# Token tower with windowed messages, decayed attention and top-two expert feed-forward

A Trainium2 kernel in raw Bass, and a series of changes to it. Each change is traced through the code, then its result is given.

Each engine runs its own instruction stream inside one block, and named semaphores carry every ordering between streams. PE, ACT, DVE and Pool first build per-position tables, with `tab_rest` as a two-slot exchange buffer, and gather them through `onehot` matmuls. Three rounds of windowed message passing follow on two halves of the chunks, interleaved so that half `x` works in banks `4 * x` to `4 * x + 3` while half `y` finishes its update. Eight quads of 128 chunks then go through decayed attention and a router, and an expert feed-forward with `w1_hi` and `w1_lo` closes the kernel. The large buffer `slab` is reused by these phases through overlapping views, while Pool splits the weights into high and low halves early in its stream.

## The inputs

The reference program's inputs, by name, type and shape:

~~~text
x: int32 [32, 256]
L0_tok_emb: float32 [64, 128]
L0_tok_pos: float32 [8, 128]
L0_tok_lw1: float32 [128, 256]
L0_tok_lb1: float32 [256]
L0_tok_lw2: float32 [256, 128]
L0_tok_lb2: float32 [128]
L0_tok_lln_g: float32 [128]
L0_tok_lln_b: float32 [128]
L0_tok_pool_w: float32 [128, 128]
L0_tok_pool_b: float32 [128]
L0_tok_msg_w1: float32 [256, 128]
L0_tok_msg_b1: float32 [128]
L0_tok_msg_w2: float32 [128, 128]
L0_tok_msg_b2: float32 [128]
L0_tok_upd_w1: float32 [256, 128]
L0_tok_upd_b1: float32 [128]
L0_tok_upd_w2: float32 [128, 128]
L0_tok_upd_b2: float32 [128]
L0_tok_mln_g: float32 [128]
L0_tok_mln_b: float32 [128]
L0_tok_bc_w: float32 [128, 128]
L0_tok_bc_b: float32 [128]
L0_tok_fln_g: float32 [128]
L0_tok_fln_b: float32 [128]
L0_tok_head_w: float32 [128, 64]
L0_attn_w_qkv: float32 [64, 192]
L0_attn_w_proj: float32 [64, 64]
L0_attn_b_proj: float32 [64]
L0_attn_slopes: float32 [8]
L0_ffn_Wr: float32 [64, 8]
L0_ffn_W1s: float32 [64, 256]
L0_ffn_b1s: float32 [256]
L0_ffn_W2s: float32 [256, 64]
L0_ffn_b2s: float32 [64]
L0_ffn_W1p: float32 [8, 64, 256]
L0_ffn_b1p: float32 [8, 256]
L0_ffn_W2p: float32 [8, 256, 64]
L0_ffn_b2p: float32 [8, 64]
~~~

## The kernel

This version passes the check below. Parts that the changes do not touch are left out, as marked.

~~~python
from contextlib import ExitStack
import concourse.bass as bass
from concourse import mybir
from concourse.alu_op_type import AluOpType as ALU
ACT = mybir.ActivationFunctionType
F32 = mybir.dt.float32
F16 = mybir.dt.float16
BF16 = mybir.dt.bfloat16
I32 = mybir.dt.int32
AX_X = mybir.AxisListType.X
P = 128
VOCAB, POS, DT, ROUNDS, WIN = 64, 8, 128, 3, 4
NB, SEQ = 32, 256
CPB = SEQ // POS
NCHUNK = NB * CPB
HALF = NCHUNK // 2
HB = HALF // CPB
D, H, DH = 64, 8, 8
CH = 128
F, E = 256, 8
NT1 = 2 * (E + 1)
EPS = 1e-5
WARM = 12
PER_QUAD = 47
POOL_PER_QUAD = 3
SW = 64.0
NQ = NCHUNK // P
QT = P * POS
TAB = DT + D
TABP = TAB + DT
C_ID, C_CEN, C_DIFF, C_CAUS, C_II, C_BLK = 0, 128, 256, 384, 512, 576
C_THR, C_LOW, C_COL, C_INV, C_NEGC, C_END = 640, 648, 712, 720, 752, 880
W_Q, W_K, W_V, W_KC, W_QC, W_P, W_R, W_END = 0, 256, 512, 576, 640, 704, 768, 776
T_L1, T_L2, T_MA, T_MB, T_M2, T_UA, T_UB, T_U2 = 0, 256, 512, 640, 768, 896, 1024, 1152
T_PW, T_BC, T_BCT, T_HW, T_END = 1280, 1408, 1536, 1664, 1728
(B_L1, B_L2, B_LG, B_LB, B_PB, B_M1, B_M2, B_U1, B_MG, B_MB, B_BC, B_FG, B_FB, B_END) = (
    0, 2, 3, 4, 5, 6, 7, 8, 9, 10, 11, 12, 13, 14)
class Steps:
    def __init__(self, eng, sem):
        self.eng, self.sem, self.origin, self.k = eng, sem, 0, 0
    def step(self, ins):
        ins.then_inc(self.sem, 1)
        self.k += 1
    def settle(self):
        self.eng.wait_ge(self.sem, self.origin + self.k)
    def enter(self, i, first, per):
        self.start = self.origin + self.k
        self.per = per
        self.origin, self.k = self.start + (i - first) * per, 0
    def leave(self, times):
        assert self.k == self.per, ("steps in the loop's body", self.k)
        self.origin, self.k = self.start + times * self.per, 0
def build(nc, ids, emb, pos, consts, towerw, towerb, updb2, attnw, bproj, slopes, w1, b1, w2, b2, out):
    mask_rows = nc.dram_tensor("mask_rows", [NQ, E * POS, P], F32).ap()
    out_v = out.rearrange("b (j c) d -> (b j) (c d)", c=POS)
    with ExitStack() as ctx:
        def sb(name, shape, dt=F32):
            return ctx.enter_context(nc.sbuf_tensor(name, shape, dt))
        PS = ctx.enter_context(nc.psum_tensor("PS", [P, 8, 512], F32))
        BANK_A, BANK_T, BANK_Q, BANK_O = 4, 5, 6, 7
        cst = sb("cst", [P, C_END])
        ident = cst[:, C_ID:C_ID + P]
        identb = sb("identb", [P, P], BF16)
        identh = sb("identh", [P, P], F16)
        pair_sum = sb("pair_sum", [P, D], F16)
        tw = sb("tw", [P, T_END])
        tb = sb("tb", [P, B_END])
        updb2_bc = sb("updb2_bc", [P, DT])
        bproj_bc = sb("bproj_bc", [P, D])
        slope_bc = sb("slope_bc", [P, H])
        slope_row = sb("slope_row", [P, H, DH])
        neg_slope = sb("neg_slope", [P, H])
        slope_col = sb("slope_col", [D, 1])
        wa = sb("wa", [P, W_END])
        wa_hi = sb("wa_hi", [P, W_END], F16)
        wa_lo = sb("wa_lo", [P, W_END], F16)
        w1_hi = sb("w1_hi", [P, NT1, P], F16)
        w1_lo = sb("w1_lo", [P, NT1, P], F16)
# ... lines 79 to 81 left out
        minus_half = sb("minus_half", [P, POS])
        slab2 = sb("slab2", [P, POS * NCHUNK // 2])
        onehot = slab2[:, :].bitcast(BF16).rearrange("p (c n) -> p c n", c=POS)
        embt = sb("embt", [P, DT])
        postab = sb("postab", [P, 4, DT])
        htab = sb("htab", [P, 4, DT])
        table = sb("table", [P, POS, TABP], BF16)
        table3 = sb("table3", [P, POS, TABP], BF16)
        bcparts = sb("bcparts", [P, 3, NQ, TAB], BF16)
        rt = sb("rt", [P, TAB])
        bx = sb("bx", [P, TAB])
        gh = sb("gh", [P, D])
        fb_bc = sb("fb_bc", [P, P])
        hb = sb("hb", [P, D])
        hT = sb("hT", [P, 2, HALF])
        slab = sb("slab", [P, 10240])
        w1_raw = slab[:, 10240 - NT1 * P:10240]
        pre = slab[:, 0:2 * (WIN + 1) * HALF].rearrange("p (f d n) -> p f d n", f=2, d=WIN + 1)
        slab3 = sb("slab3", [P, 12 * HALF])
        def part3(k, n, dt=F32):
            x = slab3[:, k * HALF:(k + n) * HALF]
            return x if dt is F32 else x.bitcast(dt)
        lnT, g1 = part3(0, 1), part3(1, 2).rearrange("p (f n) -> p f n", f=2)
        xt = part3(3, 1).rearrange("p (t n) -> p t n", t=4)
        locd = part3(4, 2).rearrange("p (c k v) -> p c k v", c=POS, k=2)
        locdb = part3(6, 2).rearrange("p (c k v) -> p c k v", c=POS, k=2)
        tab_top = sb("tab_top", [P, 2, TABP], BF16)
        tab_rest = slab[:, 2 * (WIN + 1) * HALF:2 * (WIN + 1) * HALF + 2 * TABP].rearrange("p (k n) -> p k n", k=2)
        a_sb = part3(8, 2).rearrange("p (f n) -> p f n", f=2)
        msum = part3(10, 2).rearrange("p (f n) -> p f n", f=2)
        agg_sb = a_sb
        gu_sb = msum
        rtok = lnT.rearrange("p (t n) -> p t n", t=4), g1[:, 0, :].rearrange("p (t n) -> p t n", t=4)
        bc_rest = slab[:, 0:NQ * TAB // 2]
        ids_stage = slab[:, 0:4 * NCHUNK].bitcast(I32).rearrange("p (k n) -> p k n", k=2)
        psT16 = PS[:, BANK_T, :].bitcast(F16)
        GR = 6
        gring = slab[:, 0:GR * QT].rearrange("p (s n) -> p s n", s=GR)
        mb = slab[:, GR * QT:GR * QT + 4 * QT].rearrange("p (s n) -> p s n", s=4)
        h_res = sb("h_res", [P, NQ * POS * D])
        xs1 = sb("xs1", [P, QT], F16)
        xs2 = sb("xs2", [P, NQ * QT], F16)
        u_sb = part3(3, 1).rearrange("p (c n) -> p c n", c=POS)
        xn = part3(1, 1).rearrange("p (c n) -> p c n", c=POS)
        xhl = part3(4, 1, F16).rearrange("p (c n) -> p c n", c=POS)
        xn2 = part3(2, 1).rearrange("p (c n) -> p c n", c=POS)
        xhl2 = part3(5, 1, F16).rearrange("p (c n) -> p c n", c=POS)
        q32 = slab[:, 4 * QT:5 * QT].bitcast(F16).rearrange("p (g n) -> p g n", g=2)
        k32 = slab[:, 5 * QT:6 * QT].bitcast(F16).rearrange("p (g n) -> p g n", g=2)
        qk_hi = sb("qk_hi", [P, 4, 512], F16)
        vx = sb("vx", [P, POS, 2, 160])
        vdec = sb("vdec", [P, 4, D])
        ktok = sb("ktok", [P, 4, D])
        sbd = sb("sbd", [P, 4, D])
        qdec = sb("qdec", [P, 4, CH])
        probs = slab[:, 0:4 * QT].rearrange("p (s j n) -> p s j n", s=2, j=4)
        decay = sb("decay", [P, 4, 2, CH])
        kdec = sb("kdec", [P, D])
        dec = sb("dec", [D, CH])
        ostk = part3(8, 1, F16)
        st = {n: sb(f"st_{n}", [P, POS, 6]) for n in ("t", "u", "f", "a", "c")}
        stx = {n: sb(f"stx_{n}", [P, 6, POS]) for n in ("t", "u", "f", "a", "c")}
# ... lines 144 to 151 left out
        mtok = sb("mtok", [P, P])
        top_row = sb("top_row", [P, P])
        updb1_all = sb("updb1_all", [P, 1])
        mT = sb("mT", [D, P])
# ... lines 156 to 160 left out
        SEMS = {}
        def s(name):
            if name not in SEMS:
                SEMS[name] = ctx.enter_context(nc.semaphore(name))
            return SEMS[name]
        block = ctx.enter_context(nc.Block())
        @block.sync
        def _(sp):
# ... lines 169 to 176 left out
            for k in range(4):
                if k >= 2:
                    sp.wait_ge(s("onehot_ready"), k - 1)
                sp.dma_start(ids_stage[:, k % 2, :],
                             ids[2 * k * NCHUNK:2 * (k + 1) * NCHUNK].partition_broadcast(P)
                             ).then_inc(s(f"ld_ids{k}"), 16)
            sp.dma_start(updb2_bc[:, :], updb2.partition_broadcast(P)).then_inc(s("ld_rows"), 16)
            sp.dma_start(bproj_bc[:, :], bproj.partition_broadcast(P)).then_inc(s("ld_rows"), 16)
            sp.dma_start(w2_sb[:, :, :], w2.rearrange("p (t n) -> p t n", t=NT1)).then_inc(s("ld_ffn"), 16)
# ... lines 186 to 208 left out
        def _(pe):
            def mm(o, lhsT, rhs, start=True, stop=True):
                return nc.tensor.matmul(o, lhsT, rhs, start=start, stop=stop, skip_group_check=True)
            pe.wait_ge(s("xt_ready"), 4)
            for k in range(4):
                i = nc.tensor.transpose(PS[:, 0, k * P:(k + 1) * P], xt[:, k, :], ident)
            i.then_inc(s("xtT"), 1)
            pe.wait_ge(s("ld_tow"), 32)
# ... lines 217 to 222 left out
            for k in range(4):
                i = mm(PS[:, 3, k * P:(k + 1) * P], htab[:, k, :], ident, start=False, stop=True)
            i.then_inc(s("mlp2"), 1)
            pe.wait_ge(s("gh_ready"), 1)
            mm(PS[:, 4, 0:D], cst[:, C_CEN:C_CEN + P], gh[:, :]).then_inc(s("ghc"), 1)
            pe.wait_ge(s("rt_ready"), 1)
            mm(PS[:, 4, 192:193], tw[:, T_UB:T_UB + P], tb[:, B_M2:B_M2 + 1])
            mm(PS[:, 4, 64:64 + D], fb_bc[:, :], tw[:, T_HW:T_HW + D]).then_inc(s("hb_mm"), 1)
            pe.wait_ge(s("hb_ready"), 1)
            mm(PS[:, 4, 128:128 + D], tw[:, T_BCT:T_BCT + P], rt[:, DT:TAB]).then_inc(s("bx_mm"), 1)
            pe.wait_ge(s("locb_ready"), 1)
            pe.wait_ge(s("onehot_ready"), 4)
            pe.wait_ge(s("bx_ready"), 1)
            for c in range(POS + 2):
                if c >= 2:
                    pe.wait_ge(s("tab_ready"), c - 1)
                    pe.wait_ge(s("tab_mid"), c - 1)
                if c < POS:
                    mm(PS[:, 5 + c % 2, 0:TAB], locdb[:, c, :, :], rt[:, :])
                    mm(PS[:, 5 + c % 2, TAB:TABP], locd[:, c, :, :], tw[:, T_PW:T_PW + P]).then_inc(s("tab_mm"), 1)
                if c >= 2:
                    b = c - 2
                    for f in range(2):
                        oh = onehot[:, b, f * HALF:(f + 1) * HALF]
                        mm(PS[:, 4 * f, :], table[:, b, TAB:TABP], oh, start=b == 0, stop=False)
                        i = mm(PS[:, 4 * f, :], table3[:, b, TAB:TABP], oh, start=False, stop=b == POS - 1)
                        if b == POS - 1:
                            i.then_inc(s("summ"), 1)
            def t_first(f, k):
                pe.wait_ge(s(f"h_ready{f}"), k)
                mm(PS[:, 4 * f + 1, :], tw[:, T_MB:T_MB + P], hT[:, f, :])
                mm(PS[:, 4 * f, :], tw[:, T_MA:T_MA + P], hT[:, f, :]).then_inc(s(f"t_ab{f}"), 1)
            def keep_warm(bank, n):
                for _ in range(n):
                    mm(PS[:, bank, :], identb[:, :], onehot[:, 0, 0:HALF])
            t_first(0, 1)
            pe.wait_ge(s("top_ready"), 1)
            pe.wait_ge(s("ld_rows"), 32)
            for w in range(2 * ROUNDS + 1):
                x, y, rx, ry = w % 2, (w + 1) % 2, w // 2, (w - 1) // 2
                if w >= 1:
                    pe.wait_ge(s(f"t_gu{y}"), ry + 1)
                    for t in range(4):
                        i = mm(PS[:, 4 * y, t * P:(t + 1) * P], gu_sb[:, y, t * P:(t + 1) * P],
                               tw[:, T_U2:T_U2 + P], start=False, stop=True)
                    i.then_inc(s(f"t_r{y}"), 1)
                if w < 2 * ROUNDS:
                    if w == 1:
                        pe.wait_ge(s("h_ready1"), 1)
                    mm(PS[:, 4 * x + 3, :], tw[:, T_UA:T_UA + P], hT[:, x, :], start=True, stop=False)
                if w >= 1:
                    keep_warm(4 * y + 3, WARM)
                    pe.wait_ge(s(f"t_xc{y}"), 4 * ry + 4)
                    for t in range(4):
                        i = nc.tensor.transpose(PS[:, 4 * y + 1, t * P:(t + 1) * P], rtok[y][:, t, :], ident)
                    i.then_inc(s(f"t_T{y}"), 1)
                if w + 1 < 2 * ROUNDS:
                    t_first(y, (w + 1) // 2 + 1)
                if w < 2 * ROUNDS:
                    pe.wait_ge(s(f"t_sum{x}"), rx + 1)
                    mm(PS[:, 4 * x + 2, :], tw[:, T_M2:T_M2 + P], msum[:, x, :]).then_inc(s(f"t_agg{x}"), 1)
                    pe.wait_ge(s(f"t_a{x}"), rx + 1)
                    mm(PS[:, 4 * x, :], top_row[:, :],
                       updb2_bc[:, :].rearrange("p (o n) -> p o n", o=1).broadcast_to([P, 4, DT]), start=True, stop=False)
                    for t in range(4):
                        mm(PS[:, 4 * x, t * P:(t + 1) * P], hT[:, x, t * P:(t + 1) * P], ident, start=False, stop=False)
                    pe.wait_ge(s(f"t_aggs{x}"), rx + 1)
                    mm(PS[:, 4 * x + 3, :], tw[:, T_UB:T_UB + P], agg_sb[:, x, :], start=False, stop=True
                       ).then_inc(s(f"t_u{x}"), 1)
            for f in range(2):
                pe.wait_ge(s(f"h_ready{f}"), ROUNDS + 1)
                for q in range(4 * f, 4 * f + 4):
                    o = PS[:, q // 2, (q % 2) * TAB:(q % 2 + 1) * TAB]
                    i = mm(o, hT[:, q // 4, (q % 4) * P:(q % 4 + 1) * P], bx[:, :])
                i.then_inc(s("bc_mm"), 1)
            def a_rows(q, pair, free):
                bank = BANK_A if pair % 2 == 0 else BANK_Q
                if pair >= 2:
                    pe.wait_ge(s("a_ucopy"), q * 4 + pair - 1)
                elif free is not None:
                    pe.wait_ge(s(free[0]), free[1])
                for c in (2 * pair, 2 * pair + 1):
                    o = PS[:, bank, (c % 2) * TAB:(c % 2 + 1) * TAB]
                    oh = onehot[:, c:c + 1, bass.ds(q * P, P)]
                    for part in range(3):
                        mm(o, identb[:, :], bcparts[:, part:part + 1, bass.ds(q, 1), :], start=part == 0, stop=False)
                    mm(o, oh, table[:, c, 0:TAB], start=False, stop=False)
                    i = mm(o, oh, table3[:, c, 0:TAB], start=False, stop=True)
                i.then_inc(s("a_mm"), 1)
            def a_transposes(q):
                pe.wait_ge(s("a_lo"), q + 1)
                pe.wait_ge(s("a_hi"), q + 1)
                for c in range(POS):
                    i = nc.tensor.transpose(psT16[:, c * P:(c + 1) * P], xhl[:, c, :], identh[:, :])
                i.then_inc(s("a_T"), 1)
            def c_transposes(q):
                pe.wait_ge(s("c_lo"), q + 1)
                pe.wait_ge(s("c_hi"), q + 1)
                for c in range(POS):
                    i = nc.tensor.transpose(psT16[:, c * P:(c + 1) * P], xhl2[:, c, :], identh[:, :])
                i.then_inc(s("c_T"), 1)
            def c_router(q):
                pe.wait_ge(s("xs2_ready"), q + 1)
                for c in range(POS):
                    x = xs2[:, bass.ds(q * QT + c * P, P)]
                    o = PS[:, BANK_T, c * E:(c + 1) * E]
                    mm(o, x, wa_hi[:, W_R:W_R + E], start=True, stop=False)
                    i = mm(o, x, wa_lo[:, W_R:W_R + E], start=False, stop=True)
                i.then_inc(s("r_mm"), 1)
            def c_mask_transpose(q):
                pe.wait_ge(s("m_ready"), q + 1)
                nc.tensor.transpose(PS[:, BANK_T, 0:P], mtok[:, :], ident).then_inc(s("m_T"), 1)
            def b_queries_keys(q, uses):
                for u in uses:
# ... lines 337 to 341 left out
                    x = xs1[:, half * 512:(half + 1) * 512]
                    mm(PS[:, u % 4, :], wa_hi[:, w + g * P:w + (g + 1) * P], x, start=True, stop=False)
                    mm(PS[:, u % 4, :], wa_lo[:, w + g * P:w + (g + 1) * P], x, start=False, stop=True
                       ).then_inc(s("qk_mm"), 1)
            def b_values(q):
                pe.wait_ge(s("a_ucopy"), q * 4 + 8 if not isinstance(q, int) else min(q * 4 + 8, 4 * NQ))
                for n in range(8):
                    o = PS[:, BANK_Q, n * D:(n + 1) * D]
                    x = xs1[:, n * CH:(n + 1) * CH]
                    mm(o, x, wa_hi[:, W_V:W_V + D], start=True, stop=False)
                    i = mm(o, x, wa_lo[:, W_V:W_V + D], start=False, stop=True)
                i.then_inc(s("v_mm"), 1)
                for b in range(4):
                    o = PS[:, BANK_A, b * D:(b + 1) * D]
                    x = xs1[:, 2 * b * CH:(2 * b + 1) * CH]
                    mm(o, x, wa_hi[:, W_KC:W_KC + D], start=True, stop=False)
                    i = mm(o, x, wa_lo[:, W_KC:W_KC + D], start=False, stop=True)
                i.then_inc(s("ktok_mm"), 1)
            def b_chunk_queries(q):
                x = xs1[:, :].rearrange("p (b a n) -> p b a n", b=4, a=2)[:, :, 1, :]
                mm(PS[0:D, BANK_T, :], wa_hi[:, W_QC:W_QC + D], x, start=True, stop=False)
                mm(PS[0:D, BANK_T, :], wa_lo[:, W_QC:W_QC + D], x, start=False, stop=True).then_inc(s("qc_mm"), 1)
            def b_state(q):
                pe.wait_ge(s("ktok_ready"), q + 1)
                pe.wait_ge(s("vdec_ready"), q + 1)
                for b in range(4):
                    i = mm(PS[0:D, BANK_A, 256 + b * D:256 + (b + 1) * D], ktok[:, b, :], vdec[:, b, :])
                i.then_inc(s("kv_mm"), 1)
# ... lines 370 to 396 left out
            def b_project(q):
                pe.wait_ge(s("olo_ready"), q * 2 + 2)
                for c in range(POS):
                    o = PS[:, BANK_O, c * D:(c + 1) * D]
                    x = ostk[:, c:QT:POS]
                    mm(o, x, wa_hi[:, W_P:W_P + D], start=True, stop=False)
                    i = mm(o, x, wa_lo[:, W_P:W_P + D], start=False, stop=True)
                i.then_inc(s("proj_mm"), 1)
            def quad(q, has_n, has_a, has_c):
# ... lines 406 to 451 left out
            a_transposes(0)
            pe.wait_ge(s("wa_ready"), 1)
            pe.wait_ge(s("zero_ready"), 5)
            pe.wait_ge(s("xs1_ready"), 1)
# ... lines 456 to 464 left out
            def l1(q, t):
                if not isinstance(q, int) or q > 0 or t >= 2:
                    pe.wait_ge(s("gelu_done"), q * NT1 + t - 1)
                for w, first in ((w1_hi, True), (w1_lo, False)):
                    for half in range(2):
                        i = mm(PS[:, 2 * (t % 2) + half, :], w[:, t, :],
                               xs2[:, bass.ds(q * QT + half * 512, 512)], start=first, stop=not first)
                i.then_inc(s("l1_done"), 1)
# ... lines 473 to 489 left out
            def fold(q):
                pe.wait_ge(s("ylo_ready"), q + 1)
                for c in range(POS):
                    o = PS[:, BANK_Q, c * D:(c + 1) * D]
                    mm(o, y_hi[:, c * P:(c + 1) * P], pair_sum[:, :], start=True, stop=False)
                    i = mm(o, y_lo[:, c * P:(c + 1) * P], pair_sum[:, :], start=False, stop=True)
                i.then_inc(s("f_mm"), 1)
# ... lines 497 to 540 left out
        def _(act):
            def a(o, i, f=ACT.Identity, **kw):
                return nc.scalar.activation(o, i, f, **kw)
            act.dma_start(cst[:, :], consts).then_inc(s("ld_cst"), 16)
            act.dma_start(slope_bc[:, :], slopes.partition_broadcast(P)).then_inc(s("ld_slope"), 16)
            act.dma_start(slope_col[:, :], bass.AP(tensor=slopes.tensor, offset=slopes.offset,
                                                   ap=[[1, H], [0, DH], [1, 1]])).then_inc(s("ld_slope"), 16)
            act.dma_start(wa[:, :], attnw).then_inc(s("ld_attn"), 16)
            act.dma_start(w1_raw, w1).then_inc(s("ld_w1"), 16)
            act.wait_ge(s("slope_ready"), 2)
# ... lines 551 to 563 left out
            a(locd[:, :, :, :], PS[:, 3, :].rearrange("p (c o v) -> p c o v", o=1, v=VOCAB)
              .broadcast_to([P, POS, 2, VOCAB]), bias=tb[:, B_L2:B_L2 + 1]).then_inc(s("loc_ready"), 1)
            act.wait_ge(s("ghc"), 1)
            a(rt[:, DT:TAB], PS[:, 4, 0:D]).then_inc(s("rt_ready"), 1)
            act.wait_ge(s("hb_mm"), 1)
            a(updb1_all[:, :], PS[:, 4, 192:193], bias=tb[:, B_U1:B_U1 + 1]).then_inc(s("updb1_ready"), 1)
            a(hb[:, :], PS[:, 4, 64:64 + D]).then_inc(s("hb_ready"), 1)
            act.wait_ge(s("bx_mm"), 1)
            a(bx[:, DT:TAB], PS[:, 4, 128:128 + D]).then_inc(s("bx_ready"), 1)
            for c in range(POS):
                act.wait_ge(s("tab_mm"), c + 1)
                if c >= 2:
                    act.wait_ge(s("tab_mid"), c - 1)
                a(tab_top[:, c % 2, :], PS[:, 5 + c % 2, 0:TABP], ACT.Copy).then_inc(s("tab_hi"), 1)
            for f in range(2):
                act.wait_ge(s("summ"), f + 1)
# ... lines 580 to 582 left out
            for w in range(2 * ROUNDS + 1):
                x, y, rx, ry = w % 2, (w + 1) % 2, w // 2, (w - 1) // 2
                if w < 2 * ROUNDS:
                    act.wait_ge(s(f"t_ab{x}"), rx + 1)
                    a(a_sb[:, x, :], PS[:, 4 * x, :], bias=tb[:, B_M1:B_M1 + 1]).then_inc(s(f"t_a{x}"), 1)
                if w >= 1:
                    act.wait_ge(s(f"t_u{y}"), ry + 1)
                    a(gu_sb[:, y, :], PS[:, 4 * y + 3, :], ACT.Gelu, bias=updb1_all[:, :]).then_inc(s(f"t_gu{y}"), 1)
                if w < 2 * ROUNDS:
                    for d in range(WIN + 1):
                        act.wait_ge(s(f"t_pre{x}"), 5 * rx + d + 1)
                        v = pre[:, x, d, :].rearrange("p (b n) -> p b n", b=HB)[:, :, d:CPB]
                        a(v, v, ACT.Gelu).then_inc(s(f"t_g{x}"), 1)
# ... lines 596 to 603 left out
            def a_copies(q, pairs):
                for c2 in pairs:
                    act.wait_ge(s("a_stat"), q * 4 + c2 + 1)
                    if c2 == 0 and (not isinstance(q, int) or q > 0):
                        act.wait_ge(s("a_u_used"), q)
                    src = PS[:, BANK_A if c2 % 2 == 0 else BANK_Q, 0:2 * TAB].rearrange("p (c n) -> p c n", c=2)[:, :, DT:TAB]
                    a(u_sb[:, 2 * c2:2 * c2 + 2, :], src, ACT.Copy).then_inc(s("a_ucopy"), 1)
            def a_high(q):
                act.wait_ge(s("a_xn"), q + 1)
                if not isinstance(q, int) or q > 0:
                    act.wait_ge(s("a_T"), q)
                a(xhl[:, :, 0:D], xn[:, :, :], ACT.Copy).then_inc(s("a_hi"), 1)
            def a_evacuate(q):
                act.wait_ge(s("a_T"), q + 1)
                if not isinstance(q, int) or q > 0:
                    act.wait_ge(s("qc_mm"), q)
                    act.wait_ge(s("ktok_mm"), q)
                a(xs1[:, :].rearrange("p (n c) -> p c n", c=POS), psT16.rearrange("p (c n) -> p c n", c=POS),
                  ACT.Copy).then_inc(s("xs1_ready"), 1)
            def c_high(q):
                act.wait_ge(s("c_xn"), q + 1)
                if not isinstance(q, int) or q > 0:
                    act.wait_ge(s("c_T"), q)
                a(xhl2[:, :, 0:D], xn2[:, :, :], ACT.Copy).then_inc(s("c_hi"), 1)
            def c_evacuate(q):
                act.wait_ge(s("c_T"), q + 1)
                a(xs2[:, bass.ds(q * QT, QT)], psT16, ACT.Copy).then_inc(s("xs2_ready"), 1)
            def c_exp(q):
                act.wait_ge(s("r_log"), q + 1)
                a(rexp[:, :, :], rlog[:, :, :], ACT.Exp, scale=1.0 / SW).then_inc(s("r_exp"), 1)
            def c_mask_copy(q):
                act.wait_ge(s("m_T"), q + 1)
                if not isinstance(q, int) or q > 0:
                    act.wait_ge(s("m_stored"), q * 16)
                a(mT[:, :], PS[0:D, BANK_T, 0:P], ACT.Copy).then_inc(s("mT_ready"), 1)
            def b_high(q, uses):
                for u in uses:
                    act.wait_ge(s("qk_mm"), q * 8 + u + 1)
                    if not isinstance(q, int) or q > 0 or u >= 4:
                        act.wait_ge(s("qk_split"), q * 8 + u - 3)
                    a(qk_hi[:, u % 4, :], PS[:, u % 4, :], ACT.Copy).then_inc(s("qk_hi_ready"), 1)
# ... lines 645 to 701 left out
            def y_high(q):
                act.wait_ge(s("y_acc"), q + 1)
                if not isinstance(q, int) or q > 0:
                    act.wait_ge(s("f_mm"), q)
                a(y_hi[:, :], yacc[:, :], ACT.Copy).then_inc(s("yhi_ready"), 1)
            def store(q):
                act.wait_ge(s("f_used"), q + 1)
                act.dma_start(out_v[bass.ds(q * P, P), :], obuf[:, :]).then_inc(s("out_done"), 16)
            def gelu(q, t):
                act.wait_ge(s("l1_done"), q * NT1 + t + 1)
                if not isinstance(q, int) or 9 * q + t // 2 - 2 > 0:
                    act.wait_ge(s("l2_done"), q * 9 + t // 2 - 2)
                a(gring[:, t % GR, :], PS[:, 2 * (t % 2):2 * (t % 2) + 2, :], ACT.Gelu,
                  bias=b1_sb[:, t:t + 1], scale=1.0 / SW).then_inc(s("gelu_done"), 1)
            def ffn(q, first, has_fold):
                for t in range(first, NT1):
                    gelu(q, t)
                    if t == 2 and has_fold:
                        y_high(q - 1)
                    if t == 8 and has_fold:
                        store(q - 1)
# ... lines 723 to 739 left out
        def _(dve):
# ... lines 741 to 757 left out
            dve.wait_ge(s("ld_cst"), 16)
            v.tensor_copy(identb[:, :], ident).then_inc(s("identb_ready"), 1)
            v.tensor_copy(identh[:, :], ident).then_inc(s("identb_ready"), 1)
            dve.wait_ge(s("ld_slope"), 32)
            v.tensor_copy(slope_row[:, :, :], slope_bc[:, :].rearrange("p (h o) -> p h o", o=1)
                          .broadcast_to([P, H, DH])).then_inc(s("slope_ready"), 1)
            v.tensor_scalar(neg_slope[:, :], slope_bc[:, :], -1.0, None, ALU.mult).then_inc(s("slope_ready"), 1)
            v.tensor_copy(rt[:, 0:DT], ident).then_inc(s("rt_id"), 1)
            v.tensor_copy(pair_sum[:, :], cst[:, C_II:C_II + D]).then_inc(s("zero_ready"), 1)
            dve.wait_ge(s("ld_emb"), 64)
# ... lines 768 to 791 left out
            for c in range(POS):
# ... lines 793 to 796 left out
                if c >= 2:
                    dve.wait_ge(s("tab_ready"), c - 1)
                tt(tab_rest[:, c % 2, :], acc, top, ALU.subtract).then_inc(s("tab_mid"), 1)
            dve.wait_ge(s("decay_raw"), 8)
            tt(decay[:, :, :, :].rearrange("p j g c -> p (j g) c"), decay[:, :, :, :].rearrange("p j g c -> p (j g) c"),
# ... lines 802 to 806 left out
            def seqs(x):
                return x.rearrange("p (b n) -> p b n", b=HB)
# ... lines 809 to 811 left out
            def messages(f, r, lags):
                for d in lags:
                    if d == 0:
                        dve.wait_ge(s(f"t_a{f}"), r + 1)
                    tt(seqs(pre[:, f, d, :])[:, :, d:CPB], seqs(PS[:, 4 * f + 1, :])[:, :, 0:CPB - d],
                       seqs(a_sb[:, f, :])[:, :, d:CPB], ALU.add).then_inc(s(f"t_pre{f}"), 1)
# ... lines 818 to 862 left out
            def bc_d(x, width):
                return x.rearrange("p (c o) -> p c o", o=1).broadcast_to([P, POS, width])
            def a_stats(q, pairs):
                for c2 in pairs:
                    dve.wait_ge(s("a_mm"), q * 4 + c2 + 1)
                    for c in (2 * c2, 2 * c2 + 1):
                        bank = BANK_A if c2 % 2 == 0 else BANK_Q
                        i = v.bn_stats(st["f"][:, c, :], PS[:, bank, (c % 2) * TAB:(c % 2) * TAB + DT])
                        if c % 2 == 0:
                            ch.step(i)
                    i.then_inc(s("a_stat"), 1)
                if pairs[-1] == 3:
                    dve.wait_ge(s("a_stat"), q * 4 + 4)
                    if not isinstance(q, int) or q > 0:
                        dve.wait_ge(s("rstd_f"), q)
                    stats_tail(8, "f", DT)
            def a_hidden_stats(q):
                dve.wait_ge(s("a_h"), q + 1)
                for c in (1, 2, 3, 4, 5, 6, 7, 0):
                    ch.step(v.bn_stats(st["a"][:, c, :], h_res[:, bass.ds(q * POS * D + c * D, D)]))
                ch.settle()
                stats_tail(8, "a", D)
            def c_stats(q):
                if not isinstance(q, int) or q >= 0:
                    dve.wait_ge(s("h2_done"), q + 1)
                for c in (1, 2, 3, 4, 5, 6, 7, 0):
                    ch.step(v.bn_stats(st["c"][:, c, :], h_res[:, bass.ds(q * POS * D + c * D, D)]))
                ch.settle()
                stats_tail(8, "c", D)
            def c_logits(q):
                dve.wait_ge(s("r_mm"), q + 1)
                ps = PS[:, BANK_T, 0:POS * E].rearrange("p (c e) -> p c e", c=POS)
                ch.step(v.tensor_reduce(rmax[:, 0, :], ps, op=ALU.max, axis=AX_X))
                ch.settle()
                tt(rlog[:, :, :], ps, bc_d(rmax[:, 0, :], E), ALU.subtract).then_inc(s("r_log"), 1)
            def c_top2(q):
# ... lines 899 to 904 left out
                ch.settle()
                wj = rw[:, :, :].rearrange("p c (o j) -> p c o j", o=1).broadcast_to([P, POS, E, E])
                we = rw[:, :, :].rearrange("p c (e o) -> p c e o", o=1).broadcast_to([P, POS, E, E])
                tt(rge[:, :, :, :], wj, we, ALU.is_ge).then_inc(s("r_ge"), 1)
            def c_top2_rest(q):
                dve.wait_ge(s("r_df"), q + 1)
                ch.step(v.tensor_reduce(rank[:, :, :], rdf[:, :, :, :], op=ALU.add, axis=AX_X))
                ch.settle()
                thr = cst[:, C_THR:C_THR + E].rearrange("p (o n) -> p o n", o=1).broadcast_to([P, POS, E])
                ch.step(tt(rank[:, :, :], rank[:, :, :], thr, ALU.is_lt))
                ch.settle()
# ... lines 916 to 935 left out
            def b_decayed_values(q):
                dve.wait_ge(s("vx_ready"), q * 2 + 2)
                if not isinstance(q, int) or q > 0:
                    dve.wait_ge(s("kv_mm"), q)
                pv = PS[:, BANK_Q, :].rearrange("p (b a n) -> p b a n", b=4, a=2)[:, :, 0, :]
                tt(vdec[:, :, :], pv, kdec[:, :].rearrange("p (o n) -> p o n", o=1).broadcast_to([P, 4, D]),
                   ALU.mult).then_inc(s("vdec_ready"), 1)
            def b_decayed_queries(q):
                dve.wait_ge(s("qc_mm"), q + 1)
                if not isinstance(q, int) or q > 0:
                    dve.wait_ge(s("pv_done"), q * 4)
                tt(qdec[0:D, :, :], PS[0:D, BANK_T, :].rearrange("p (b n) -> p b n", b=4),
                   dec[:, :].rearrange("p (o n) -> p o n", o=1).broadcast_to([D, 4, CH]), ALU.mult
                   ).then_inc(s("qdec_ready"), 1)
            def b_masked_state(q):
                dve.wait_ge(s("kv_mm"), q + 1)
                tt(sbd[0:D, :, :], PS[0:D, BANK_A, 256:512].rearrange("p (b n) -> p b n", b=4),
                   cst[0:D, C_BLK:C_BLK + D].rearrange("p (o n) -> p o n", o=1).broadcast_to([D, 4, D]), ALU.mult
                   ).then_inc(s("sbd_ready"), 1)
            def b_mask(q, n):
                b = n // 2
                for j in (2 * (n % 2), 2 * (n % 2) + 1):
# ... lines 958 to 960 left out
                    tt(probs[:, b % 2, j, :].rearrange("p (a n) -> p a n", a=2),
                       PS[:, j, :].rearrange("p (a n) -> p a n", a=2),
                       decay[:, j, :, :].rearrange("p (o g) c -> p o (g c)", o=1).broadcast_to([P, 2, 2 * CH]),
                       ALU.mult).then_inc(s("mask_done"), 1)
            def b_output_low(q):
                for k in range(2):
                    dve.wait_ge(s("ohi_ready"), q * 2 + k + 1)
                    hi = ostk[0:D, :].rearrange("p (b a n) -> p b a n", b=4, a=2)[:, :, k, :]
                    lo = ostk[D:P, :].rearrange("p (b a n) -> p b a n", b=4, a=2)[:, :, k, :]
                    tt(lo, PS[64 * k:64 * k + 64, BANK_O, :].rearrange("p (b n) -> p b n", b=4), hi, ALU.subtract
                       ).then_inc(s("olo_ready"), 1)
            def b_residual(q):
                hq = h_res[:, bass.ds(q * POS * D, POS * D)]
                dve.wait_ge(s("proj_mm"), q + 1)
                dve.wait_ge(s("h_bias"), q + 1)
                v.scalar_tensor_tensor(hq, PS[:, BANK_O, :], SW ** -2, hq, ALU.mult, ALU.add
                                       ).then_inc(s("h2_done"), 1)
# ... lines 978 to 1040 left out
            def y_low(q):
                dve.wait_ge(s("yhi_ready"), q + 1)
                if not isinstance(q, int) or q > 0:
                    dve.wait_ge(s("f_mm"), q)
                tt(y_lo[:, :], yacc[:, :], y_hi[:, :], ALU.subtract).then_inc(s("ylo_ready"), 1)
            def finish(q):
                dve.wait_ge(s("f_mm"), q + 1)
                if not isinstance(q, int) or q > 0:
                    dve.wait_ge(s("out_done"), q * 16)
                tt(obuf[:, :], PS[:, BANK_Q, :], h_res[:, bass.ds(q * POS * D, POS * D)], ALU.add).then_inc(s("f_used"), 1)
# ... lines 1051 to 1057 left out
                    use_unit(q, unit)
                v.tensor_copy(rmax[:, 0, :], rmax[:, 0, :]).then_inc(s("y_acc"), 1)
            dve.wait_ge(s("ld_ffn"), 48)
            ffn(0, False)
            with dve.Fori(1, NQ) as q:
                ffn(q, True)
            y_low(NQ - 1)
            finish(NQ - 1)
        @block.gpsimd
        def _(pool):
            g = nc.gpsimd
            chp = Steps(pool, s("pool_step"))
            g.memset(minus_half[:, :], -0.5).then_inc(s("half_ready"), 1)
            pool.wait_ge(s("half_ready"), 1)
            g.memset(table3[:, :, :], 0.0).then_inc(s("table3_zero"), 1)
            pool.wait_ge(s("table3_zero"), 1)
            def power(key, count, n=POS):
                pool.wait_ge(s("stats_" + key), count)
                g.tensor_tensor(rstd[key][:, 0:n], stx[key][:, 4, 0:n], minus_half[:, 0:n], ALU.pow
                                ).then_inc(s("rstd_" + key), 1)
            power("t", 1, 4)
            def split(raw, hi, lo, ready):
                chp.step(g.tensor_scalar(raw, raw, SW, 0.0, ALU.mult, ALU.add))
                chp.settle()
                chp.step(g.tensor_copy(hi, raw))
                chp.settle()
                g.tensor_tensor(lo, raw, hi, ALU.subtract).then_inc(s(ready), 1)
            pool.wait_ge(s("ld_attn"), 16)
            split(wa[:, :], wa_hi[:, :], wa_lo[:, :], "wa_ready")
            g.memset(vx[:, :, :, :], 0.0).then_inc(s("zero_ready"), 1)
            g.memset(mtok[:, :], 0.0).then_inc(s("zero_ready"), 1)
            g.memset(sbd[:, :, :], 0.0).then_inc(s("zero_ready"), 1)
            chp.step(g.memset(top_row[:, :], 0.0))
            chp.settle()
            g.memset(top_row[0:1, :], 1.0).then_inc(s("top_ready"), 1)
            pool.wait_ge(s("top_ready"), 1)
            g.memset(qdec[64:128, :, :], 0.0).then_inc(s("zero_ready"), 1)
            pool.wait_ge(s("zero_ready"), 5)
            for c in range(POS):
                pool.wait_ge(s("tab_mid"), c + 1)
                g.tensor_tensor(table3[64:128, c, :], tab_rest[64:128, c % 2, :], table[64:128, c, :], ALU.subtract
                                ).then_inc(s("tab_ready"), 1)
            pool.wait_ge(s("tab_ready"), POS)
            pool.wait_ge(s("ld_w1"), 16)
            split(w1_raw.rearrange("p (t n) -> p t n", t=NT1), w1_hi[:, :, :], w1_lo[:, :, :], "w1_ready")
            for r in range(ROUNDS):
                power("t", r + 2, 4)
                power("u", r + 1, 4)
            def bc_d(x, width):
                return x.rearrange("p (c o) -> p c o", o=1).broadcast_to([P, POS, width])
            def bc_row(x):
                return x.rearrange("p (o n) -> p o n", o=1).broadcast_to([P, POS, D])
            def h_rows(q):
                return h_res[:, bass.ds(q * POS * D, POS * D)].rearrange("p (c n) -> p c n", c=POS)
            def a_hidden(q):
                power("f", q + 1)
                pool.wait_ge(s("rstd_f"), q + 1)
                pool.wait_ge(s("a_ucopy"), q * 4 + 4)
                g.tensor_tensor(xn[:, :, :], u_sb[:, :, :], bc_d(rstd["f"][:, :], D), ALU.mult
                                ).then_inc(s("a_u_used"), 1)
                pool.wait_ge(s("a_u_used"), q + 1)
                g.tensor_tensor(h_rows(q), xn[:, :, :], bc_row(hb[:, :]), ALU.add).then_inc(s("a_h"), 1)
            def normalize(q, key, x, x_hl):
                power(key, q + 1)
                chp.step(g.tensor_tensor(x[:, :, :], h_rows(q), bc_d(stx[key][:, 5, :], D), ALU.subtract))
                chp.settle()
                pool.wait_ge(s("rstd_" + key), q + 1)
                g.tensor_tensor(x[:, :, :], x[:, :, :], bc_d(rstd[key][:, :], D), ALU.mult
                                ).then_inc(s(key + "_xn"), 1)
                if key == "a":
                    g.tensor_tensor(h_rows(q), h_rows(q), bc_row(bproj_bc[:, :]), ALU.add).then_inc(s("h_bias"), 1)
                pool.wait_ge(s(key + "_xn"), q + 1)
                pool.wait_ge(s(key + "_hi"), q + 1)
                g.tensor_tensor(x_hl[:, :, D:2 * D], x[:, :, :], x_hl[:, :, 0:D], ALU.subtract
                                ).then_inc(s(key + "_lo"), 1)
            def c_ranks(q):
                low = cst[:, C_LOW:C_LOW + E * E].rearrange("p (o n) -> p o n", o=1).broadcast_to([P, POS, E * E])
                flat = rge[:, :, :, :].rearrange("p c e j -> p c (e j)")
                pool.wait_ge(s("r_ge"), q + 1)
                chp.step(g.tensor_tensor(flat, flat, low, ALU.mult))
                chp.settle()
                g.tensor_tensor(rdf[:, :, :, :], rge[:, :, :, :], rge[:, :, :, :].rearrange("p c e j -> p c j e"),
                                ALU.subtract).then_inc(s("r_df"), 1)
            def quad(q, has_n, has_a, has_c):
# ... lines 1142 to 1147 left out
                if has_c:
                    c_ranks(q - 1)
            pool.wait_ge(s("hb_ready"), 1)
            pool.wait_ge(s("ld_rows"), 32)
            a_hidden(0)
            normalize(0, "a", xn, xhl)
            a_hidden(1)
            quad(0, True, True, False)
            with pool.Fori(1, NQ - 2) as q:
                chp.enter(q, 1, POOL_PER_QUAD)
                quad(q, True, True, True)
# ... lines 1159 to 1163 left out
_INS = ["ids", "emb", "pos", "consts", "towerw", "towerb", "updb2", "attnw", "bproj", "slopes", "w1", "b1", "w2", "b2"]
def shape_constants():
    import numpy as np
    c = np.zeros((P, C_END), np.float32)
    c[:, C_ID:C_ID + P] = np.eye(P)
    c[:, C_CEN:C_CEN + P] = np.eye(P) - 1.0 / DT
    e, t = np.arange(CH)[:, None], np.arange(CH)[None, :]
    c[:, C_DIFF:C_DIFF + CH] = np.maximum(t - e, 0)
# ... lines 1172 to 1183 left out
    c[:, C_COL + 4] = -1.0 * (CH - p)
    c[:, C_INV:C_INV + CPB] = 1.0 / np.minimum(np.arange(CPB) + 1, WIN + 1)
    c[:, C_NEGC:C_NEGC + CH] = -np.arange(CH)
    return c
def laid_out(inputs):
# ... lines 1189 to 1193 left out
    def tiles(x, n):
        return np.concatenate([x[P * i:P * (i + 1)] for i in range(n)], axis=1)
    def col(x):
        return x.reshape(-1, P).T
    def slots(x):
        return np.repeat(x.reshape(D, H, 1, DH), 4, axis=2).reshape(D, H * 4 * DH)
# ... lines 1200 to 1212 left out
    arrays = {
        "ids": a["x"].reshape(NCHUNK, POS).T.reshape(-1),
        "emb": t["emb"], "pos": t["pos"], "consts": shape_constants(),
        "towerw": np.concatenate([t["lw1"], tiles(t["lw2"], 2), tiles(t["msg_w1"], 2), t["msg_w2"],
# ... lines 1217 to 1228 left out
def kernel(**inputs):
# ... lines 1230 to 1234 left out
    for name in _INS:
        args[name] = nc.dram_tensor(f"in_{name}", arrays[name].shape, mybir.dt.from_np(arrays[name].dtype),
                                    kind="ExternalInput").ap()
    args["out"] = nc.dram_tensor("out_0", (NB, SEQ, D), F32, kind="ExternalOutput").ap()
# ... lines 1239 to 1242 left out
~~~

## The check

Each version is built for the chip and then run in the instruction-level simulator with its race detector on. The run must end, and the outputs must be finite and agree with the reference within bounds. A version can fail by a data race (a PSUM bank conflict among them), a semaphore race, a deadlock, NaN or inf, wrong values, a read of memory that it has not written, or a refusal by the build. The simulator fills memory that was never written with NaN and refuses most reads of bytes that still belong to an earlier tile.

## Change 1, to the kernel above

~~~diff
--- before.py
+++ after.py
@@ -106,7 +106,7 @@
         locd = part3(4, 2).rearrange("p (c k v) -> p c k v", c=POS, k=2)
         locdb = part3(6, 2).rearrange("p (c k v) -> p c k v", c=POS, k=2)
         tab_top = sb("tab_top", [P, 2, TABP], BF16)
-        tab_rest = slab[:, 2 * (WIN + 1) * HALF:2 * (WIN + 1) * HALF + 2 * TABP].rearrange("p (k n) -> p k n", k=2)
+        tab_rest = slab[:, 6 * NCHUNK:6 * NCHUNK + 2 * TABP].rearrange("p (k n) -> p k n", k=2)
         a_sb = part3(8, 2).rearrange("p (f n) -> p f n", f=2)
         msum = part3(10, 2).rearrange("p (f n) -> p f n", f=2)
         agg_sb = a_sb
~~~

The change moves `tab_rest` within `slab`, from the columns starting at `2 * (WIN + 1) * HALF` to those starting at `6 * NCHUNK`, with its size and shape unchanged. Two things are to be checked: whether the new columns of `tab_rest` share no bytes with `w1_raw` while either is live, and whether every write and read of `tab_rest` stays ordered against the other users of `slab`, `ids_stage` and `pre`.

`tab_rest` now spans columns 6144 to 6783 of `slab`, two slots of `TABP` = 320. `w1_raw` is `slab[:, 10240 - NT1 * P:10240]`, columns 7936 to 10239. ACT starts `act.dma_start(w1_raw, w1)` with no wait in front of it, so those bytes may arrive while the table loop runs. The two views lie 1152 columns apart, so neither that load nor Pool's split of `w1_raw` meets a byte of `tab_rest`.

`ids_stage` covers columns 0 to 4095 and `pre` covers 0 to 5119, both below 6144. Inside `tab_rest`, DVE's write for `c` waits from `c` = 2 on for `tab_ready` at `c - 1`, which counts the Pool subtraction that last read slot `c % 2`. Pool reads only after `tab_mid` reaches `c + 1`.

`mb` begins at `GR * QT` = 6144 and covers the new columns, but it belongs to the expert stage. The router's masks need Pool's `c_ranks`, which stands behind `pool.wait_ge(s("tab_ready"), POS)`. All eight reads are complete before a mask exists.

Verdict: it passes the check.

Result: the version passed the check.

## Change 2, to the kernel above

~~~diff
--- before.py
+++ after.py
@@ -20,7 +20,6 @@
 F, E = 256, 8
 NT1 = 2 * (E + 1)
 EPS = 1e-5
-WARM = 12
 PER_QUAD = 47
 POOL_PER_QUAD = 3
 SW = 64.0
@@ -252,9 +251,6 @@
                 pe.wait_ge(s(f"h_ready{f}"), k)
                 mm(PS[:, 4 * f + 1, :], tw[:, T_MB:T_MB + P], hT[:, f, :])
                 mm(PS[:, 4 * f, :], tw[:, T_MA:T_MA + P], hT[:, f, :]).then_inc(s(f"t_ab{f}"), 1)
-            def keep_warm(bank, n):
-                for _ in range(n):
-                    mm(PS[:, bank, :], identb[:, :], onehot[:, 0, 0:HALF])
             t_first(0, 1)
             pe.wait_ge(s("top_ready"), 1)
             pe.wait_ge(s("ld_rows"), 32)
@@ -271,7 +267,6 @@
                         pe.wait_ge(s("h_ready1"), 1)
                     mm(PS[:, 4 * x + 3, :], tw[:, T_UA:T_UA + P], hT[:, x, :], start=True, stop=False)
                 if w >= 1:
-                    keep_warm(4 * y + 3, WARM)
                     pe.wait_ge(s(f"t_xc{y}"), 4 * ry + 4)
                     for t in range(4):
                         i = nc.tensor.transpose(PS[:, 4 * y + 1, t * P:(t + 1) * P], rtok[y][:, t, :], ident)
@@ -1097,7 +1092,6 @@
                 pool.wait_ge(s("tab_mid"), c + 1)
                 g.tensor_tensor(table3[64:128, c, :], tab_rest[64:128, c % 2, :], table[64:128, c, :], ALU.subtract
                                 ).then_inc(s("tab_ready"), 1)
-            pool.wait_ge(s("tab_ready"), POS)
             pool.wait_ge(s("ld_w1"), 16)
             split(w1_raw.rearrange("p (t n) -> p t n", t=NT1), w1_hi[:, :, :], w1_lo[:, :, :], "w1_ready")
             for r in range(ROUNDS):
~~~

The change removes `WARM`, `keep_warm` and its call in the round loop, and deletes Pool's wait on `tab_ready` for `POS` before the split of `w1_raw`. Two things are to be checked: whether no later read or accumulation depends on what `keep_warm` wrote into bank `4 * y + 3`, and whether Pool's instructions after the `table3` loop touch nothing that its subtractions still read or write.

`keep_warm(4 * y + 3, WARM)` wrote its bank after PE's wait on `t_gu{y}`, when ACT had finished reading it. The next round's matmul there uses `T_UA` with `start=True` over all 512 columns, so it overwrites. Nothing depends on the removed writes.

The last subtraction reads `tab_rest[64:128, c % 2, :]` on 64 partitions. The next Pool instruction is the split's `g.tensor_scalar` over `w1_raw` on 128 partitions. Their columns, 5440 to 5759 for `c` = 7 and 7936 to 10239, are disjoint, but their partitions are not. The Trainium skill, "GPSIMD Engine Reference", says that each core serves its sixteen partitions of an instruction and moves on without waiting for other cores. Counted from each start, partitions 64 to 79 belong to core 0 in the subtraction and to core 4 in the split.

`ld_w1` counts only a DMA. `tab_mid` at 8 shows that DVE saw `tab_ready` at 6, so subtractions 6 and 7 may still run. Core 4, idle in them, can read partitions 64 to 79 while core 0 still does, and Pool races with itself.

Verdict: it fails with a data race.

Result: the version failed with a data race.

~~~text
RaceCondition: Serialization hazard (Pool instruction with Q7 core 0 reading SBUF partitions 64-79 then Pool instruction with Q7 core 4 reading SBUF partitions 64-79): the earlier instruction is Pool instruction #25 and engine Pool is only synchronized with Pool instructions through #23 when the current instruction issues; two Q7 cores both reading, or both writing, the same 16 SBUF partitions at the same time can corrupt data and hang the Pool engine (seen on trn2 hardware). Make the Pool engine wait for the earlier instruction's completion before it issues the current one.
Earlier instruction:
[cut]
~~~

## Change 3, to the kernel above

~~~diff
--- before.py
+++ after.py
@@ -113,7 +113,7 @@
         gu_sb = msum
         rtok = lnT.rearrange("p (t n) -> p t n", t=4), g1[:, 0, :].rearrange("p (t n) -> p t n", t=4)
         bc_rest = slab[:, 0:NQ * TAB // 2]
-        ids_stage = slab[:, 0:4 * NCHUNK].bitcast(I32).rearrange("p (k n) -> p k n", k=2)
+        ids_stage = slab[:, 0:6 * NCHUNK].bitcast(I32).rearrange("p (k n) -> p k n", k=3)
         psT16 = PS[:, BANK_T, :].bitcast(F16)
         GR = 6
         gring = slab[:, 0:GR * QT].rearrange("p (s n) -> p s n", s=GR)
@@ -270,6 +270,11 @@
                     if w == 1:
                         pe.wait_ge(s("h_ready1"), 1)
                     mm(PS[:, 4 * x + 3, :], tw[:, T_UA:T_UA + P], hT[:, x, :], start=True, stop=False)
+                    pe.wait_ge(s(f"t_a{x}"), rx + 1)
+                    mm(PS[:, 4 * x, :], top_row[:, :],
+                       updb2_bc[:, :].rearrange("p (o n) -> p o n", o=1).broadcast_to([P, 4, DT]), start=True, stop=False)
+                    for t in range(4):
+                        mm(PS[:, 4 * x, t * P:(t + 1) * P], hT[:, x, t * P:(t + 1) * P], ident, start=False, stop=False)
                 if w >= 1:
                     keep_warm(4 * y + 3, WARM)
                     pe.wait_ge(s(f"t_xc{y}"), 4 * ry + 4)
@@ -281,11 +286,6 @@
                 if w < 2 * ROUNDS:
                     pe.wait_ge(s(f"t_sum{x}"), rx + 1)
                     mm(PS[:, 4 * x + 2, :], tw[:, T_M2:T_M2 + P], msum[:, x, :]).then_inc(s(f"t_agg{x}"), 1)
-                    pe.wait_ge(s(f"t_a{x}"), rx + 1)
-                    mm(PS[:, 4 * x, :], top_row[:, :],
-                       updb2_bc[:, :].rearrange("p (o n) -> p o n", o=1).broadcast_to([P, 4, DT]), start=True, stop=False)
-                    for t in range(4):
-                        mm(PS[:, 4 * x, t * P:(t + 1) * P], hT[:, x, t * P:(t + 1) * P], ident, start=False, stop=False)
                     pe.wait_ge(s(f"t_aggs{x}"), rx + 1)
                     mm(PS[:, 4 * x + 3, :], tw[:, T_UB:T_UB + P], agg_sb[:, x, :], start=False, stop=True
                        ).then_inc(s(f"t_u{x}"), 1)
~~~

The change gives `ids_stage` three slots over `6 * NCHUNK` columns, and issues the wait on `t_a` and the `updb2_bc` and `hT` matmuls earlier in each round step. Two things are to be checked: whether `t_a` can reach `rx + 1` without PE work queued behind that wait, and whether the `ids_stage` slots actually accessed share no live bytes with `w1_raw`.

`t_a{x}` is incremented by ACT's `a_sb` activation, which waits for `t_ab{x}` at `rx + 1`. PE produces that in `t_first`: before the loop for `w` = 0, and in step `w - 1` for every later step. From `w` = 1 on, PE has also passed its wait on `t_gu{y}`, and ACT issues that Gelu after the same step's `a_sb` activation. The Trainium skill, "PSUM — Partial Sum Buffer", gives ScalarE a strict FIFO queue, so nothing behind PE's new wait is needed to satisfy it.

The moved matmuls open bank `4 * x` after ACT has read it. Until the `gu_sb` matmuls of step `w + 1`, PE writes only banks `4 * y`, `4 * y + 1`, `4 * y + 3`, `4 * x + 2` and `4 * x + 3`, so the partial sum stays intact.

Each `ids_stage` slot holds 2048 columns with either slot count. SP's four loads index `k % 2`, hence columns 0 to 4095. Even the unused third slot ends at column 6143, below `w1_raw` at 7936, so no load of ids reaches the weights.

Verdict: it passes the check.

Result: the version passed the check.

## Change 4, to the kernel above

~~~diff
--- before.py
+++ after.py
@@ -20,7 +20,6 @@
 F, E = 256, 8
 NT1 = 2 * (E + 1)
 EPS = 1e-5
-WARM = 12
 PER_QUAD = 47
 POOL_PER_QUAD = 3
 SW = 64.0
@@ -252,9 +251,6 @@
                 pe.wait_ge(s(f"h_ready{f}"), k)
                 mm(PS[:, 4 * f + 1, :], tw[:, T_MB:T_MB + P], hT[:, f, :])
                 mm(PS[:, 4 * f, :], tw[:, T_MA:T_MA + P], hT[:, f, :]).then_inc(s(f"t_ab{f}"), 1)
-            def keep_warm(bank, n):
-                for _ in range(n):
-                    mm(PS[:, bank, :], identb[:, :], onehot[:, 0, 0:HALF])
             t_first(0, 1)
             pe.wait_ge(s("top_ready"), 1)
             pe.wait_ge(s("ld_rows"), 32)
@@ -271,7 +267,6 @@
                         pe.wait_ge(s("h_ready1"), 1)
                     mm(PS[:, 4 * x + 3, :], tw[:, T_UA:T_UA + P], hT[:, x, :], start=True, stop=False)
                 if w >= 1:
-                    keep_warm(4 * y + 3, WARM)
                     pe.wait_ge(s(f"t_xc{y}"), 4 * ry + 4)
                     for t in range(4):
                         i = nc.tensor.transpose(PS[:, 4 * y + 1, t * P:(t + 1) * P], rtok[y][:, t, :], ident)
~~~

The change removes the constant `WARM`, the helper `keep_warm` and its call, so PE no longer issues the repeated matmuls into bank `4 * y + 3`. Two things are to be checked: whether the next accumulation in bank `4 * y + 3` begins correctly without those writes, and whether semaphores alone order the transposes into bank `4 * y + 1` after that bank's earlier readers.

Bank `4 * y + 3` is read by ACT's `ACT.Gelu` into `gu_sb`, which increments `t_gu{y}`. PE waits for that count at the head of step `w`. Its next accumulation there, in step `w + 1`, opens with the `T_UA` matmul at `start=True`, writing 128 partitions by 512 columns; `T_UB` then adds with `start=False`. The group therefore clears and fills its own bank, and the removed matmuls supplied neither data nor bits. After the rounds, the `bx` matmuls into banks 0 to 3 also use the default `start=True`.

The earlier readers of what `t_first` wrote into bank `4 * y + 1` are DVE's `messages`, one increment of `t_pre{f}` per lag. In step `w - 1` ACT waits for `t_pre` up to `5 * rx + 5` for this same half, and only later in its stream issues the Gelu that increments `t_gu{y}`. PE's wait for `t_gu{y}` at `ry + 1` therefore covers all five reads. The wait for `t_xc{y}` at `4 * ry + 4` orders the source `rtok[y]`. Semaphores alone hold the transposes back.

Verdict: it passes the check.

Result: the version passed the check.

## Change 5, to the kernel above

~~~diff
--- before.py
+++ after.py
@@ -1082,8 +1082,6 @@
                 chp.step(g.tensor_copy(hi, raw))
                 chp.settle()
                 g.tensor_tensor(lo, raw, hi, ALU.subtract).then_inc(s(ready), 1)
-            pool.wait_ge(s("ld_attn"), 16)
-            split(wa[:, :], wa_hi[:, :], wa_lo[:, :], "wa_ready")
             g.memset(vx[:, :, :, :], 0.0).then_inc(s("zero_ready"), 1)
             g.memset(mtok[:, :], 0.0).then_inc(s("zero_ready"), 1)
             g.memset(sbd[:, :, :], 0.0).then_inc(s("zero_ready"), 1)
@@ -1098,6 +1096,9 @@
                 g.tensor_tensor(table3[64:128, c, :], tab_rest[64:128, c % 2, :], table[64:128, c, :], ALU.subtract
                                 ).then_inc(s("tab_ready"), 1)
             pool.wait_ge(s("tab_ready"), POS)
+            pool.wait_ge(s("ld_attn"), 16)
+            split(wa[:, :], wa_hi[:, :], wa_lo[:, :], "wa_ready")
+            pool.wait_ge(s("wa_ready"), 1)
             pool.wait_ge(s("ld_w1"), 16)
             split(w1_raw.rearrange("p (t n) -> p t n", t=NT1), w1_hi[:, :, :], w1_lo[:, :, :], "w1_ready")
             for r in range(ROUNDS):
~~~

The change moves Pool's wait on `ld_attn` and the split of `wa` from before the memsets to after the `table3` loop, and adds a wait on `wa_ready`. Two things are to be checked: whether every reader of `wa_hi` and `wa_lo` waits for `wa_ready` without holding up work Pool now needs first, and whether the `chp` step counts still match each `settle` in the new order.

The printed matmuls with `wa_hi` and `wa_lo` on the attention's input take `xs1` as their other operand, and ACT writes `xs1` after `a_T`. PE issues `a_transposes(0)`, then `pe.wait_ge(s("wa_ready"), 1)`, and only then waits for `xs1_ready`. `a_transposes(0)` needs `a_lo`, which Pool produces in `normalize(0, "a", xn, xhl)`, behind its own new wait on `wa_ready`. The count is therefore already 1 when PE reaches its wait.

`chp` counts in the order in which the code is traced, with origin 0. The `top_row` memset is now step 1, the `wa` split takes steps 2 and 3, and the `w1_raw` split takes 4 and 5. Each `settle` follows its step and waits for exactly 1, 2, 3, 4 or 5. The total after the `w1_raw` split stays five, so the count at which the loop over quads enters does not change. The wait on `tab_ready` at `POS` separates the 64-partition subtractions from the split, and `wa_ready` separates the two splits.

Verdict: it passes the check.

Result: the version passed the check.
